# A change to a kernel

A Trainium2 kernel in raw Bass. Each change is traced through the code before it is run; then its result is given, and at the end why.

## The inputs

From the reference program:

~~~python
kernel_name = 'mk_xattn_ffn_d1_seqx_r2_d04bd8'
~~~

The reference program's inputs, by name, type and shape:

~~~text
x: float32 [4, 2048, 512]
ctx_768: float32 [4, 77, 384]
L0_xattn_Wq: float32 [512, 512]
L0_xattn_bq: float32 [512]
L0_xattn_Wk: float32 [384, 512]
L0_xattn_bk: float32 [512]
L0_xattn_Wv: float32 [384, 512]
L0_xattn_bv: float32 [512]
L0_xattn_Wo: float32 [512, 512]
L0_xattn_bo: float32 [512]
L0_ffn_expert_embeddings: float32 [8, 512]
L0_ffn_first_linear: float32 [8, 1024, 512]
L0_ffn_second_linear: float32 [8, 512, 1024]
~~~

## The kernel

This version passes the check below. Parts that the changes do not touch are left out, as marked.

~~~python
from contextlib import ExitStack
import numpy as np
import concourse.bass as bass
from concourse import mybir
F32 = mybir.dt.float32
F16 = mybir.dt.float16
BF16 = mybir.dt.bfloat16
I32 = mybir.dt.int32
U32 = mybir.dt.uint32
ALU = mybir.AluOpType
ACT = mybir.ActivationFunctionType
AX_X = mybir.AxisListType.X
RMAX = bass.bass_isa.ReduceOp.max
P = 128
SLAB = 212832
B, SEQ, D = 4, 2048, 512
N = B * SEQ
T = N // P
TG = 2
NG = T // TG
GW = TG * P
TPB = SEQ // P
# ... lines 23 to 26 left out
E, I, CAP = 8, 1024, 1024
# ... lines 28 to 34 left out
XO = 5
XR = 528
XB = [2, 2, 4, 8, 16, 16, 16]
# ... lines 38 to 43 stand in the diff
FROM_PE = "early tx q s pv o t2 lg pos inv w1p gT f1 f2"
FROM_ACT = ("kvf n1 hi kb0 xTh qf low e rs phi of x1T bend pick ex w1hi w2hi xn xhi hhi")
FROM_DVE = ("v zero amax scale fact bor lo kb1 own embc lns lna seed1 normv raw mx "
            "cl sm r xTl x1 l2s l2a seed2 lgc dd mask pm sx gd put pickv acc up idx w1x w2x w1y w1s w2s w1lo w2lo "
            "xlo hlo y gt gs")
FROM_POOL = "made vz allmax chain normp qlo olo pz pn plo n2p w1r w2r"
class Count:
    def __init__(self, sem):
        self.sem, self.n = sem, 0
    def up(self, ins):
# ... lines 54 to 56 left out
def steps(gen, n):
    for _ in range(n):
        next(gen, None)
def alternate(*gens):
    gens = list(gens)
    while gens:
        for gen in list(gens):
            try:
                next(gen)
            except StopIteration:
                gens.remove(gen)
def xattn_moe(nc, x, ctxT, wq, bq, wk, bk, wv, bv, wo, bo, embT, w1T, w2T, out, xrow):
    ctx = ExitStack()
    with ctx:
        slab = ctx.enter_context(nc.sbuf_tensor("slab", [P, SLAB], mybir.dt.uint8))
        base = nc.sbuf_base - SLAB
        place = [base]
        def size_of(shape, dt):
            return (int(np.prod(shape[1:])) * (2 if dt in (F16, BF16) else 4) + 31) // 32 * 32
        def sb(name, shape, dt):
            t = nc.alloc_sbuf_tensor_at(name, shape, dt, offset=place[0])
            place[0] += size_of(shape, dt)
            assert place[0] <= base + SLAB, (name, place[0] - base)
            return t
        identf = sb("identf", [P, P], F32)
        onesh = sb("onesh", [P, P], F16)
        trih = sb("trih", [P, P], F16)
        iota = sb("iota", [P, P], F32)
# ... lines 85 to 95 left out
        scr = sb("scr", [P, 64], F32)
        lim = sb("lim", [P, 8], F32)
        idx = sb("idx", [P, 64], I32)
        acc = sb("acc", [P, 64], F32)
        top = sb("top", [P, 64], F32)
        gix = sb("gix", [P, 64], I32)
# ... lines 102 to 108 left out
        vb = sb("vb", [P, B, 2, len(PAIRS), P], F16)
# ... lines 110 to 119 left out
        xs = sb("xs", [P, 2, D], F32)
# ... lines 121 to 145 left out
        lg = sb("lg", [P, RMAXN, E], F32)
# ... lines 147 to 155 left out
        mask = sb("mask", [P, RMAXN, E], F16)
        pm = sb("pm", [P, RMAXN, 2, E], F32)
        pk = sb("pk", [P, RMAXN, 2], F32)
        pi = sb("pi", [P, RMAXN, 2], I32)
        hc = sb("hc", [P, 2, RMAXN, 2], I32)
        hcf = sb("hcf", [P, RMAXN, 2], F32)
# ... lines 162 to 172 stand in the diff
        place[0] = early1 - size_of([P, 2, 4, I], F16)
        vsh = sb("vsh", [P, 2, B, D], F16)
        place[0] = oT_at
# ... lines 176 to 178 left out
        assert place[0] <= oT_end
        place[0] = ph_at
# ... lines 181 to 188 left out
        place[0] = early1
# ... lines 190 to 192 left out
        place[0] = early2
# ... lines 194 to 204 left out
        bT, bM = banks[0], banks[7]
        bS, bA = banks[1:5], banks[5:7]
# ... lines 207 to 211 left out
        S = {n: ctx.enter_context(nc.semaphore(n))
             for n in " ".join((LOADS, FROM_PE, FROM_ACT, FROM_DVE, FROM_POOL)).split() + rings}
# ... lines 214 to 224 left out
        VB = 16 * len(pieces)
        x_batch = [(sum(XB[:b]), sum(XB[:b + 1])) for b in range(len(XB))]
        r_span = [(sum(RG[:r]), sum(RG[:r + 1])) for r in range(len(RG))]
        span_of = [r for r, n in enumerate(RG) for _ in range(n)]
        in_dve = [n <= 8 for n in RG]
        hb, yb = banks[0:4], banks[4:8]
        amxs = {1: scr[:, 60:64], 2: amx[:, 0:4]}
        w_scale = lambda e, m: 4 + 2 * (m - 1) + e % 2
        xrow_in = {e: (e - 1) * 2 for e in range(1, E)}
        def kbv(b, a):
            return kb[:, (b + 1) % B, a, :, :].rearrange("p g (j k) -> p g j k", j=4)
# ... lines 236 to 238 left out
            return ps[:, 1 + 2 * half:3 + 2 * half, 0:GK].rearrange("p g (j k) -> p g j k", j=4)
        def four(a):
            return a.rearrange("p (g j) -> p g j", g=2)
# ... lines 242 to 252 stand in the diff
                        -3: range(22, 25), -2: range(25, 27), -1: range(27, 29), 0: range(29, 31),
                        1: range(31, 32)}[h]
# ... lines 255 to 261 left out
        def attention_done(eng):
            eng.wait_ge(S["sx"], len(RG))
# ... lines 264 to 266 left out
            eng.wait_ge(S["olo"], 2 * NG)
            eng.wait_ge(S["o"], T)
            eng.wait_ge(S["lg"], T)
            eng.wait_ge(S["ex"], len(RG))
            eng.wait_ge(S["pn"], T)
            eng.wait_ge(S["pT0"], 16 * NG)
            eng.wait_ge(S["pT1"], 16 * NG)
            eng.wait_ge(S["pv"], 2 * NG)
# ... lines 275 to 277 left out
        def sync(sp):
# ... lines 279 to 288 left out
            def load_s(t):
                if 4 <= t < T:
                    sp.wait_ge(S["lns"], t - 1)
                if 2 <= t < T:
                    sp.dma_start(xs[:, t % 2, :], x_t[t]).then_inc(S[f"l_s{t % 2}"], 16)
# ... lines 294 to 301 left out
            def store_s(R):
                t0, t1 = r_span[R]
                sp.wait_ge(S["gd"], R + 1)
                sp.dma_start(xrow.rearrange("(t p) c -> p t c", p=P)[:, t0:t1, D:XR],
                             stt[:, R % 2, 0:t1 - t0, :]).then_inc(S[f"st_s{R % 2}"], 16)
# ... lines 307 to 315 left out
            def values_place(b, k):
                if not (0 <= b < B and 0 <= k < len(pieces)):
                    return
                n, c, h, lo, hi = pieces[k]
                if k == 0:
                    sp.wait_ge(S["vz"], b + 1)
                    sp.wait_ge(S["lo"], 3)
                sp.dma_start(vb[lo - P * c:hi - P * c, b, :, n, (h % 4) * DH:(h % 4) * DH + DH],
                             vsh[lo - NKV * h:hi - NKV * h, :, b, DH * head_at(h):DH * (head_at(h) + 1)]
                             ).then_inc(S[f"vb{b}"], 16)
            def load_w(e, m):
                st, w, n = (stage1, w1T, 4) if m == 1 else (stage2, w2T, 8)
                if e:
                    sp.wait_ge(S[f"w{m}lo"], 4 * e)
                elif m == 1:
                    sp.wait_ge(S["pv"], 2 * ((B - 1) * TPB // TG))
                    sp.wait_ge(S["s"], (B - 1) * TPB)
# ... lines 333 to 410 left out
        def gpsimd(pool):
            chain = Count(S["chain"])
            def norm_pool(b):
                t0, t1 = x_batch[b]
# ... lines 415 to 423 left out
            def newton(v, y, h, o, times, done=None):
                for _ in range(times):
# ... lines 426 to 436 left out
                    ins = pool.tensor_tensor(o, h, y, ALU.mult)
# ... lines 438 to 442 left out
            def norm2_pool(R):
                n = RG[R]
                v, y, h, o = nw2[:, 0, 0:n], nw2[:, 1, 0:n], nw2[:, 2, 0:n], stt[:, R % 2, 0:n, 0]
                pool.wait_ge(S["seed2"], R + 1)
                yield from newton(v, y, h, y, 2)
                yield from newton(v, y, h, o, 1, "n2p")
# ... lines 449 to 458 left out
            def p_norm(t):
                if not 0 <= t < T:
                    return
                if t < 2:
                    pool.wait_ge(S["kb0"], 4)
                    pool.wait_ge(S["kb1"], 4)
                    pool.wait_ge(S["lo"], 3)
# ... lines 466 to 474 left out
            def all_max(n, order):
                pool.wait_ge(S["amax"], order)
                pool.partition_all_reduce(scr[:, 10 + n:11 + n], scr[:, n:n + 1], P, RMAX).then_inc(S["allmax"], 1)
            def weight_max(e, m):
                n = w_scale(e, m)
                pool.wait_ge(S[f"w{m}x"], e + 1)
                pool.partition_all_reduce(scr[:, 10 + n:11 + n], scr[:, n:n + 1], P, RMAX).then_inc(S[f"w{m}r"], 1)
# ... lines 482 to 514 left out
            for b in range(B):
                pool.memset(vb[:, b].rearrange("p a c k -> p (a c k)").bitcast(F32), 0.0).then_inc(S["vz"], 1)
# ... lines 517 to 522 left out
            first = iter(())
            second = iter(())
            for h in range(-8, T):
                G, half = divmod(h, 2)
                Q, part = divmod(h + 9, 2)
                if h == -7:
# ... lines 529 to 536 stand in the diff
                q_lo(Q, 2 * part)
                steps(first, 3)
                o_lo(G + 1, half)
                q_lo(Q, 2 * part + 1)
                steps(first, 9)
                steps(second, 2)
                p_lo(h + 5)
            attention_done(pool)
            pool.wait_ge(S["idx"], 2)
# ... lines 546 to 565 left out
        def scalar(act):
# ... lines 567 to 570 left out
            def values_copy(b):
                act.wait_ge(S["early"], 6 + b)
                act.copy(vf[0:NKV, b, :], bS[2 + b % 2][0:NKV, :]).then_inc(S["kvf"], 1)
# ... lines 574 to 590 left out
            def tx_hi(t):
# ... lines 592 to 597 left out
                act.copy(xnT[:, G % 2, 0:4, j * P:(j + 1) * P],
                         bT[:, :].rearrange("p (k n) -> p k n", k=4)).then_inc(S["xTh"], 1)
            def q_hi(G, g):
# ... lines 601 to 606 left out
                if G >= 2 and g == 0:
                    act.wait_ge(S["s"], TG * (G - 1))
# ... lines 609 to 613 left out
            def s_min(t):
                if 0 <= t < T:
                    act.wait_ge(S["cl"], 2 * t + 2)
                    act.activation(sd[:, t % SDB, :], sd[:, t % SDB, :], ACT.Relu, scale=-1.0).then_inc(S["low"], 1)
            def s_exp(t):
# ... lines 619 to 623 left out
                act.activation(sd[:, t % SDB, :], sd[:, t % SDB, :], ACT.Exp, scale=lim[:, 4:5]).then_inc(S["e"], 1)
            def r_scale(t):
                if 0 <= t < T:
                    act.wait_ge(S["r"], t + 1)
                    act.activation(rr[:, t % 2, :], rr[:, t % 2, :], ACT.Copy, scale=PSC).then_inc(S["rs"], 1)
# ... lines 629 to 637 left out
            def o_hi(G, half):
                if not 0 <= G < NG:
                    return
                n = 2 * G + half
                if n == 0:
                    act.wait_ge(S["lo"], 4)
                if G >= 2 and half == 0:
                    act.wait_ge(S["o"], TG * (G - 1))
                act.wait_ge(S["pv"], n + 1)
                src = bA[1 if 2 * G + half >= TAIL + 2 else 0][:, :]
                act.copy(o_both(G, 0, half), src)
                if n >= 2:
                    act.wait_ge(S["olo"], n - 1)
                act.copy(parto[:, half, :], src).then_inc(S["of"], 1)
            def t2_copy(t):
                if not 0 <= t < T:
                    return
                if t:
                    act.wait_ge(S["lg"], t)
                act.wait_ge(S["t2"], t + 1)
                act.copy(x1T[:, :, :].rearrange("p k n -> p (k n)"), bT[:, :]).then_inc(S["x1T"], 1)
            def second_exp(R):
                n = RG[R]
                act.wait_ge(S["dd"], R + 1)
                act.activation(ex[:, 0:n], dd[:, 0:n], ACT.Exp).then_inc(S["ex"], 1)
            def onehot(G):
                t0 = TG * G
# ... lines 665 to 672 stand in the diff
                for j in range(TG):
# ... lines 674 to 685 stand in the diff
            def w_hi(e, m, k):
                n = w_scale(e, m)
                st = stage1 if m == 1 else stage2
                if k == 0:
                    if e > 1:
                        act.wait_ge(S[f"f{m}"], f1_count(e - 2, 15) if m == 1 else 8 * (e - 1))
                    act.wait_ge(S[f"w{m}s"], e + 1)
                act.activation(w_parts(e, m, k)[0], st[:, k * 1024:(k + 1) * 1024], ACT.Copy,
                               scale=scr[:, 40 + n:41 + n]).then_inc(S[f"w{m}hi"], 1)
# ... lines 695 to 709 left out
            def h_hi(e, n, part=None):
                half, ic = divmod(n, 8)
                f = f1_count(e, n, part)
                first, count = (4 * half, 4) if part is None else (4 * half + 2 * part, 2)
# ... lines 714 to 723 left out
            act.wait_ge(S["scale"], 1)
            act.wait_ge(S["l_wq"], 16)
            act.activation(flat3(wqh[:, 0]), flat3(wqf[:, :, :]), ACT.Copy, scale=sq).then_inc(S["hi"], 1)
            tx_hi(0)
            act.wait_ge(S["scale"], 2)
            act.activation(ksh[:, 0, :], flat3(kf[:, :, :]), ACT.Copy, scale=sk).then_inc(S["hi"], 1)
# ... lines 730 to 744 left out
            act.wait_ge(S["scale"], 3)
            act.wait_ge(S["lo"], 1)
            act.activation(flat3(vsh[0:NKV, 0]), flat3(vf[0:NKV, :, :]), ACT.Copy, scale=sv[0:NKV]
                           ).then_inc(S["hi"], 1)
            ones = iter(())
# ... lines 750 to 757 stand in the diff
                tx_hi(h + 11)
                if h in (20, 36, 52):
                    second_exp((h - 20) // 16)
                s_exp(h + 6)
                steps(ones, 1)
                r_scale(h + 5)
                q_hi(Q, 2 * part)
                if h == -6:
                    act.wait_ge(S["scale"], 4)
                    act.activation(flat3(woh[:, 0]), flat3(wof[:, :, :]), ACT.Copy, scale=so).then_inc(S["hi"], 1)
                o_hi(G + 1, half)
                t2_copy(h)
                q_hi(Q, 2 * part + 1)
                steps(ones, 1)
# ... lines 772 to 796 stand in the diff
                    act.wait_ge(S["xn"], s)
                    turn_first(s - 1)
            attention_done(act)
            for n in range(8):
# ... lines 801 to 804 left out
                elif n % 2:
# ... lines 806 to 822 left out
        def tensor(pe):
            free = {"T": None, "A0": None, "A1": None, "M": None}
# ... lines 825 to 843 left out
            def tx(t):
                if not 0 <= t < T:
                    return
                if free["T"]:
                    pe.wait_ge(*free["T"])
# ... lines 849 to 853 left out
            def t2(t):
                if not 0 <= t < T:
                    return
                if free["T"]:
                    pe.wait_ge(*free["T"])
# ... lines 859 to 863 left out
            def q_mm(G, g):
                if not 0 <= G < NG:
                    return
                if G == 0 and g == 0:
                    pe.wait_ge(S["lo"], 1)
                if g == 0:
                    pe.wait_ge(S["xTl"], TG * G + TG)
                if free["A1"]:
                    pe.wait_ge(*free["A1"])
# ... lines 873 to 900 left out
            def pv_mm(G, half, n=0):
# ... lines 902 to 904 left out
                if half == 0:
                    pe.wait_ge(S["pT0"], 16 * (G + 1))
                    pe.wait_ge(S["pT1"], 16 * (G + 1))
                    if G % (TPB // TG) == 0:
                        pe.wait_ge(S[f"vb{b}"], VB)
                if free[f"A{n}"]:
                    pe.wait_ge(*free[f"A{n}"])
# ... lines 912 to 927 left out
            def o_mm(t):
# ... lines 929 to 931 left out
                if t == 0:
                    pe.wait_ge(S["l_b3"], 48)
                    pe.wait_ge(S["lo"], 4)
                if free["A0"]:
                    pe.wait_ge(*free["A0"])
# ... lines 937 to 945 left out
            def logits(t):
                if not 0 <= t < T:
                    return
                R = span_of[t]
# ... lines 950 to 952 left out
                if free["M"]:
                    pe.wait_ge(*free["M"])
# ... lines 955 to 959 left out
                ins.then_inc(S["lg"], 1)
                if t + 1 == r_span[R][1]:
                    free["M"] = S["lgc"], R + 1
            def rank(R):
                n = RG[R]
                pos = bM[:, 128:128 + n * E].rearrange("p (j e) -> p j e", j=n)
                pe.wait_ge(S["mask"], R + 1)
                if R:
                    pe.wait_ge(S["pm"], R)
                if free["M"]:
                    pe.wait_ge(*free["M"])
                pe.matmul(pos, trih[:, :], mask[:, 0:n, :], start=True, stop=False)
                for j in range(n - 1):
                    pe.matmul(pos[:, j + 1:, :], onesh[:, :],
                              mask[:, j:j + 1, :].to_broadcast([P, n - 1 - j, E]), start=False, stop=False)
# ... lines 975 to 994 stand in the diff
                    pe.wait_ge(S["x1"], T)
                if s >= 4:
                    pe.wait_ge(S["xlo"], s - 3)
# ... lines 998 to 1004 stand in the diff
                ins.then_inc(S["gT"], 1)
            def ffn1(e, n, part=None):
                half, ic = divmod(n, 8)
                f = f1_count(e, n, part)
                first, count = (4 * half, 4) if part is None else (4 * half + 2 * part, 2)
                z = (f - 1) % 4
                cols, wide = slice(first * P, (first + count) * P), count * P
# ... lines 1012 to 1017 left out
                elif f == 2:
                    pe.wait_ge(S["cl"], 2 * T)
                if n % 8 == 0:
                    if e == 0:
                        pe.wait_ge(S["xlo"], first + count)
# ... lines 1023 to 1047 left out
            pe.matmul(bM[:, P:P + TPB], trih[:, :], onesh[:, 0:TPB], start=True, stop=True).then_inc(S["early"], 1)
# ... lines 1049 to 1059 left out
            for k in range(4):
                ins = pe.matmul(bM[:, 0:E], onesf[:, :], embs[:, k, :], start=(k == 0), stop=(k == 3))
            ins.then_inc(S["early"], 1)
            tx(2)
            for h in range(-8, TAIL):
                G, half = divmod(h, 2)
# ... lines 1066 to 1072 stand in the diff
                pv_mm(G + 1, half)
                s_mm(h + 7)
                t2(h)
                q_mm(Q, 2 * part + 1)
                logits(h)
                if h in (21, 37, 53):
                    rank((h - 21) // 16)
            for h in range(TAIL, T):
                G, half = divmod(h, 2)
                H = inverted_at(h)
                pv_mm(G + 1, half, 1)
                o_mm(h)
# ... lines 1085 to 1106 stand in the diff
                ffn1(0, n, 0)
                if n == 0:
                    turn_first(2)
                elif n % 2:
# ... lines 1111 to 1117 left out
        def vector(dve):
            v = Count(S["v"])
            def then(ins):
                return v.up(ins)
# ... lines 1122 to 1143 left out
            def norm1(b):
                t0, t1 = x_batch[b]
# ... lines 1146 to 1149 left out
                dve.wait_ge(S["lna"], t1)
# ... lines 1151 to 1167 left out
            def scale_of(n, k, order, least=2.0 ** -100):
# ... lines 1169 to 1179 left out
                dve.reciprocal(scr[:, 40 + n:41 + n], scr[:, 50 + n:51 + n]).then_inc(S["scale"], 1)
# ... lines 1181 to 1247 left out
            def s_max(t, half):
# ... lines 1249 to 1251 left out
                dve.tensor_reduce(four(raw), scores(half), AX_X, ALU.max).then_inc(S["raw"], 1)
# ... lines 1253 to 1258 left out
            def s_sub(t, half):
# ... lines 1260 to 1262 left out
                dve.scalar_tensor_tensor(
# ... lines 1264 to 1266 left out
                    ALU.max, ALU.subtract).then_inc(S["cl"], 1)
            def score(t):
                if 0 <= t < T:
                    s_max(t, 0)
                    s_max(t, 1)
                    s_lim(t, 0)
                    s_lim(t, 1)
                    s_sub(t, 0)
                    s_sub(t, 1)
            def s_sum(t, half):
                if not 0 <= t < T:
                    return
                if half == 0:
                    dve.wait_ge(S["e"], t + 1)
                hs = slice(8 * half, 8 * half + 8)
                dve.tensor_reduce(sm[:, t % 2, hs], heads(t)[:, hs, :], AX_X, ALU.add).then_inc(S["sm"], 1)
            def s_recip(t):
                if not 0 <= t < T:
                    return
                if t >= 2:
                    dve.wait_ge(S["pn"], t - 1)
                dve.wait_ge(S["sm"], 2 * t + 2)
                dve.reciprocal(rr[:, t % 2, :], sm[:, t % 2, :]).then_inc(S["r"], 1)
            def residual(t):
                if not 0 <= t < T:
                    return
                slot = t % XO
                if t == 0:
                    dve.wait_ge(S["fact"], 3)
                    dve.wait_ge(S["l_b3"], 48)
                if t >= XO:
                    dve.wait_ge(S["t2"], t - XO + 1)
                    dve.wait_ge(S[f"st{slot}"], 32 * (t // XO))
                dve.wait_ge(S[f"l_r{t % RT}"], 16 * (t // RT + 1))
                dve.wait_ge(S["o"], t + 1)
                dve.scalar_tensor_tensor(x1[:, slot, :], bA[0][:, :], co, xr[:, t % RT, :], ALU.mult,
                                         ALU.add).then_inc(S["x1"], 1)
            def ln2_stats(t):
                if not 0 <= t < T:
                    return
                dve.wait_ge(S["x1"], t + 1)
                dve.bn_stats(st6b[:, t % 4, :], x1[:, t % XO, :]).then_inc(S["l2s"], 1)
            def ln2_aggr(t):
                if not 0 <= t < T:
# ... lines 1311 to 1325 stand in the diff
                    dve.wait_ge(S["made"], 5)
                dve.wait_ge(S["l2a"], t1)
                then(dve.tensor_scalar(vv, mv2[:, t0:t1, 1], EPS, None, ALU.add))
# ... lines 1329 to 1333 left out
                ins = dve.tensor_scalar(y.bitcast(I32), y.bitcast(I32), -1.0, float(0x5F3759DF), ALU.mult, ALU.add)
                if in_dve[R]:
                    then(ins)
                    yield
                    yield from newton(vv, y, h, o)
# ... lines 1339 to 1344 stand in the diff
                    if j % 4 == 3:
                        yield
                dve.wait_ge(S["v"], k)
                for j in range(n):
                    k = then(dve.max_index(ix[:, j, :], m8[:, j, :], lg[:, j, :]))
# ... lines 1350 to 1353 left out
                if not in_dve[R]:
# ... lines 1355 to 1368 left out
            def choice(R):
# ... lines 1370 to 1378 left out
                dve.tensor_tensor(mask[:, 0:n, :], oh[:, 0:n, 0, :], oh[:, 0:n, 1, :],
                                  ALU.add).then_inc(S["mask"], 1)
# ... lines 1381 to 1396 left out
                dve.tensor_tensor(stt[:, R % 2, 0:n, 2:2 + E], own_pm[:, :, 0, :], own_pm[:, :, 1, :],
                                  ALU.add).then_inc(S["gd"], 1)
# ... lines 1399 to 1402 left out
            def ranking(R):
                n = RG[R]
                pos = bM[:, 128:128 + n * E].rearrange("p (j e) -> p j e", j=n)
                dve.wait_ge(S["v"], v.n)
                dve.wait_ge(S["pos"], R + 1)
                then(dve.tensor_tensor(cumh[:, :], cumh[:, :], cumr[:, :], ALU.add))
                dve.tensor_tensor(pm[:, 0:n, 0, :], oh[:, 0:n, 0, :], pos, ALU.mult)
                dve.tensor_tensor(pm[:, 0:n, 1, :], oh[:, 0:n, 1, :], pos, ALU.mult).then_inc(S["pm"], 1)
                yield
                dve.wait_ge(S["pm"], R + 1)
                k = then(dve.tensor_reduce(pk[:, 0:n, :], pm[:, 0:n, :, :], AX_X, ALU.add))
                yield
                dve.wait_ge(S["v"], k)
                k = then(dve.tensor_scalar(pi[:, 0:n, :], pk[:, 0:n, :], -1.0, None, ALU.add))
                yield
                dve.wait_ge(S["v"], k)
                then(dve.tensor_scalar(hc[:, 1, 0:n, :], pi[:, 0:n, :], 7, None, ALU.bitwise_and))
# ... lines 1420 to 1426 stand in the diff
                yield
                dve.wait_ge(S["v"], v.n)
                dve.scalar_tensor_tensor(colf[:, R % 2, 0:n, :], ef[:, 0:n, :], 8.0, hcf[:, 0:n, :], ALU.mult,
                                         ALU.add).then_inc(S["sx"], 1)
                yield
            def value(G):
# ... lines 1433 to 1442 stand in the diff
                t0 = TG * G
                R = span_of[t0]
                j0 = t0 - r_span[R][0]
# ... lines 1446 to 1466 stand in the diff
                dve.wait_ge(S[f"l_w{m}"], 16 * (e + 1))
                for k in range(4):
                    j = then(dve.tensor_reduce(amxs[m][:, k:k + 1], st[:, k * 1024:(k + 1) * 1024], AX_X, ALU.max,
                                               apply_absolute_value=True))
                    yield
                dve.wait_ge(S["v"], j)
                dve.tensor_reduce(scr[:, n:n + 1], amxs[m], AX_X, ALU.max).then_inc(S[f"w{m}x"], 1)
                yield
            def first_max():
# ... lines 1476 to 1482 stand in the diff
                                  ALU.bitwise_and).then_inc(S["w1y"], 1)
                yield
# ... lines 1485 to 1491 stand in the diff
                    dve.wait_ge(S[f"w{m}r"], e if m == 1 else e + 1)
                k = then(dve.tensor_scalar(mm.bitcast(I32), r.bitcast(I32), 0x7F800000, None, ALU.bitwise_and))
                dve.wait_ge(S["v"], k)
                k = then(dve.tensor_scalar(mm, mm, 2.0 ** -100, 2.0 ** -5, ALU.max, ALU.mult))
                dve.wait_ge(S["v"], k)
                dve.tensor_copy(scr[:, 50 + n:51 + n], mm)
                dve.reciprocal(scr[:, 40 + n:41 + n], mm).then_inc(S[f"w{m}s"], 1)
            def w_lo(e, m, k):
                n = w_scale(e, m)
                st = stage1 if m == 1 else stage2
                hi, lo = w_parts(e, m, k)
                dve.wait_ge(S[f"w{m}hi"], 4 * e + k + 1)
                dve.scalar_tensor_tensor(lo, st[:, k * 1024:(k + 1) * 1024], scr[:, 40 + n:41 + n], hi, ALU.mult,
                                         ALU.subtract).then_inc(S[f"w{m}lo"], 1)
# ... lines 1506 to 1521 left out
            def gate_scale(e):
# ... lines 1523 to 1526 left out
                dve.tensor_scalar(gs[:, e % 2, :], gate[:, e % 2, :], scr[:, 50 + n1:51 + n1],
                                  scr[:, 50 + n2:51 + n2], ALU.mult, ALU.mult).then_inc(S["gs"], 1)
            def h_lo(e, n, part=None):
                half, ic = divmod(n, 8)
                f = f1_count(e, n, part)
                first, count = (4 * half, 4) if part is None else (4 * half + 2 * part, 2)
# ... lines 1533 to 1536 left out
            def y_row(e, s):
# ... lines 1538 to 1543 left out
                dve.scalar_tensor_tensor(ys[:, s % 4, :], yb[s % 4][:, :], gs[:, e % 2, s:s + 1], og[:, s, :],
                                         ALU.mult, ALU.add).then_inc(S["y"], 1)
            dve.memset(scr[:, :], 0.0)
            dve.memset(cumh[:, :], 0.0)
            dve.memset(acc[:, :], 0.0).then_inc(S["zero"], 1)
# ... lines 1549 to 1552 left out
            first = norm1(0)
# ... lines 1554 to 1559 left out
            dve.wait_ge(S["scale"], 1)
# ... lines 1561 to 1563 left out
            dve.scalar_tensor_tensor(flat3(wqh[:, 1]), flat3(wqf[:, :, :]), sq, flat3(wqh[:, 0]), ALU.mult,
                                     ALU.subtract).then_inc(S["lo"], 1)
# ... lines 1566 to 1570 left out
            dve.scalar_tensor_tensor(ksh[:, 1, :], flat3(kf[:, :, :]), sk, ksh[:, 0, :], ALU.mult,
                                     ALU.subtract).then_inc(S["lo"], 1)
            alternate(norm1(1), factors())
            dve.wait_ge(S["lo"], 2)
# ... lines 1575 to 1583 left out
            alternate(scale_of(2, 4, 3, 2.0 ** -50))
            ln1_stats(6)
            ln1_stats(7)
            alternate(norm1(2))
            dve.wait_ge(S["hi"], 3)
            dve.scalar_tensor_tensor(flat3(vsh[0:NKV, 1]), flat3(vf[0:NKV, :, :]), sv[0:NKV], flat3(vsh[0:NKV, 0]),
                                     ALU.mult, ALU.subtract).then_inc(S["lo"], 1)
            route = iter(())
# ... lines 1592 to 1610 stand in the diff
                s_recip(h + 5)
                tx_lo(h + 11)
                steps(route, 1)
# ... lines 1614 to 1621 stand in the diff
                if h in (-6, 1, 17, 33):
                    steps(norm1({-6: 3, 1: 4, 17: 5, 33: 6}[h]), 9)
# ... lines 1624 to 1626 left out
                if h == -7:
                    dve.wait_ge(S["early"], 10)
                    dve.tensor_scalar(embm[:, :], bM[:, 0:E], -1.0 / D, None, ALU.mult).then_inc(S["embc"], 1)
                    alternate(scale_of(3, 5, 4, 2.0 ** -50))
                    dve.wait_ge(S["embc"], 1)
                    dve.tensor_tensor(embc[:, :, :], embs[:, :, :], embm[:, :].unsqueeze(1).to_broadcast([P, 4, E]),
                                      ALU.add).then_inc(S["embc"], 1)
                if h == -6:
                    dve.wait_ge(S["scale"], 4)
                    dve.tensor_scalar(co, isv, iso, 1.0 / PSC, ALU.mult, ALU.mult).then_inc(S["fact"], 1)
                if h == -5:
                    dve.wait_ge(S["hi"], 4)
                    dve.scalar_tensor_tensor(flat3(woh[:, 1]), flat3(wof[:, :, :]), so, flat3(woh[:, 0]), ALU.mult,
                                             ALU.subtract).then_inc(S["lo"], 1)
                if h == -4:
                    alternate(bias_rows())
# ... lines 1643 to 1693 stand in the diff
            for n in range(8):
                h_lo(0, n, 0)
                if n == 0:
                    turn_first(2)
                elif n % 2:
# ... lines 1699 to 1774 left out
~~~

## The check

Each version is built for the chip and then run in the instruction-level simulator with its race detector on. The run must end, and the outputs must be finite and agree with the reference within bounds. A version can fail by a data race, a semaphore race, a deadlock, NaN or inf, wrong values, a read of memory that it has not written, or a refusal by the build. The simulator fills memory that was never written with NaN and refuses most reads of bytes that still belong to an earlier tile. The race detector takes semaphore waits and drains, with what follows from them, as order. Queue order serves between TensorE's matmuls and transposes, except in the row-tile case below; on another engine it does not order a compute instruction's write after an earlier compute instruction's read, whatever the distance. It also counts as data races, when nothing orders them, two engines on one PSUM bank and 32-partition quadrant, reads included; two matmuls from different row tiles of one tiling mode into one bank and quadrant; and two Pool instructions in which different Q7 cores both read or both write the same 16 partitions, the cores being counted from each operand's start partition. A wait on an engine's compute instruction covers its earlier compute instructions. Most reads of SBUF or PSUM bytes last written under another tensor's name are refused, padding included.

## Change 1, to the kernel above

~~~diff
--- before.py
+++ after.py
@@ -38,6 +38,7 @@
 RG = [16, 16, 16, 12, 4]
 RMAXN = 16
 TAIL = 55
+LAST = 24
 PAIRS = [(g, c) for g in range(4) for c in range(GK * g // P, (GK * (g + 1) - 1) // P + 1)]
 PASSES = ((0, 0), (1, 0), (0, 1))
 LOADS = "l_k l_wq l_v l_wo l_em l_b3 l_w1 l_w2"
@@ -162,11 +163,11 @@
         stt = sb("stt", [P, 2, RMAXN, XR - D], F32)
         rowf = sb("rowf", [P, 2, RMAXN, 2], F32)
         colf = sb("colf", [P, 2, RMAXN, 2], F32)
-        pick = sb("pick", [P, 2, TG, 2, P], F16)
-        place[0] -= 2048
+        pick = sb("pick", [P, 4, TG, 2, P], F16)
+        place[0] -= 4096
         onesf = sb("onesf", [P, P], F32)
-        place[0] += 1536
-        put = sb("put", [P, 2, TG, 2, 64], F16)
+        place[0] += 3584
+        put = sb("put", [P, 4, TG, 2, 64], F16)
         place[0] = early1 - size_of([P, 2, 4, I], F16)
         wqf = sb("wqf", [P, 4, D], F32)
         vf = sb("vf", [P, B, D], F32)
@@ -242,11 +243,14 @@
         def o_both(G, a, half):
             return oT[:, G % 2, a, 2 * half:2 * half + 2, :].rearrange("p g n -> p (g n)")
         def ones_at(h):
-            if 24 <= h < 56 and h % 2 == 0:
-                return h // 2 - 12
-            return h - 40 if 56 <= h < 64 else None
+            if 24 <= h < 56:
+                return [h // 2 - 12] if h % 2 == 0 else []
+            return [2 * h - 96, 2 * h - 95] if 56 <= h < 60 else []
         def inverted_at(h):
-            return ones_at(h - 2) if h <= 56 and h % 2 == 0 else ones_at(h - 1) if h > 56 else None
+            return ones_at(h - 2) if h <= 56 else ones_at(h - 1)
+        vector_ones = lambda G: G >= 16 and G % 2 == 1 and G not in (29, 31) or G == 30
+        act_ones = [G for G in range(NG) if not vector_ones(G)]
+        dve_ones = [G for G in range(NG) if vector_ones(G)]
         def stats_at(h):
             if h < 2:
                 return {-8: range(8, 11), -7: range(11, 14), -6: range(14, 16), -5: range(16, 19), -4: range(19, 22),
@@ -529,8 +533,10 @@
                     all_max(3, 4)
                 if h in (-5, 2, 18, 34):
                     first = norm_pool({-5: 3, 2: 4, 18: 5, 34: 6}[h])
-                if h in (16, 32, 48, 60):
-                    second = norm2_pool({16: 0, 32: 1, 48: 2, 60: 3}[h])
+                if h in (16, 32, 48, 61):
+                    second = norm2_pool({16: 0, 32: 1, 48: 2, 61: 3}[h])
+                if h == 61:
+                    steps(second, 99)
                 p_norm(h + 5)
                 steps(first, 4)
                 steps(second, 2)
@@ -665,8 +671,8 @@
                 R = span_of[t0]
                 j0 = t0 - r_span[R][0]
                 act.wait_ge(S["sx"], R + 1)
-                if G >= 2:
-                    act.wait_ge(S["inv"], G - 1)
+                if G >= 4:
+                    act.wait_ge(S["inv"], G - 3)
                 if G == 0:
                     act.wait_ge(S["own"], 2)
                     act.wait_ge(S["early"], 10)
@@ -674,12 +680,12 @@
                     row = rowf[:, R % 2, j0 + j, :]
                     n = (t0 + j) % TPB
                     for k in range(2):
-                        ins = act.activation(pick[:, G % 2, j, k, :], iota[:, :], ACT.Abs, scale=-1.0,
+                        ins = act.activation(pick[:, G % 4, j, k, :], iota[:, :], ACT.Abs, scale=-1.0,
                                              bias=row[:, k:k + 1])
                     ins.then_inc(S["bend"], 1)
                     yield
-                    wide = pick[:, G % 2, j].rearrange("p k n -> p (k n)")
-                    act.wait_ge(S["bend"], t0 + j + 1)
+                    wide = pick[:, G % 4, j].rearrange("p k n -> p (k n)")
+                    act.wait_ge(S["bend"], TG * act_ones.index(G) + j + 1)
                     act.activation(wide, wide, ACT.Relu, scale=own[:, n:n + 1],
                                    bias=local[:, n:n + 1]).then_inc(S["pick"], 1)
                     yield
@@ -750,8 +756,7 @@
             for h in range(-8, TAIL):
                 G, half = divmod(h, 2)
                 Q, part = divmod(h + 9, 2)
-                H = ones_at(h)
-                if H is not None:
+                for H in ones_at(h):
                     ones = onehot(H)
                 ln1_apply(h + 12)
                 s_min(h + 6)
@@ -772,25 +777,32 @@
                 p_hi(h + 5)
             for h in range(TAIL, T):
                 G, half = divmod(h, 2)
-                H = ones_at(h)
-                if H is not None:
-                    ones = onehot(H)
-                o_hi(G + 1, half)
                 s_min(h + 6)
                 s_exp(h + 6)
+                o_hi(G + 1, half)
                 r_scale(h + 5)
+                if h == 62:
+                    second_exp(3)
                 t2_copy(h)
                 p_hi(h + 5)
-                steps(ones, 4)
-            second_exp(3)
-            act.wait_ge(S["lo"], 3)
-            for b in range(B):
-                act.wait_ge(S[f"vb{b}"], VB)
-            for k in range(4):
-                w_hi(0, 1, k)
-            for H in range(24, 30):
-                steps(onehot(H), 4)
+                if h == 55:
+                    steps(ones, 4)
+                for H in ones_at(h):
+                    if H in act_ones:
+                        steps(onehot(H), 4)
+                if h == 62:
+                    act.wait_ge(S["lo"], 3)
+                    for b in range(B):
+                        act.wait_ge(S[f"vb{b}"], VB)
+                    for k in range(3):
+                        w_hi(0, 1, k)
+            steps(onehot(24), 4)
+            steps(onehot(26), 4)
+            steps(onehot(28), 4)
             second_exp(4)
+            steps(onehot(29), 4)
+            w_hi(0, 1, 3)
+            steps(onehot(31), 4)
             for s in range(3):
                 norm_row(0, s)
                 if s:
@@ -975,20 +987,27 @@
                 pe.matmul(pos, onesh[:, :], cumh[:, :].unsqueeze(1).to_broadcast([P, n, E]), start=False,
                           stop=True).then_inc(S["pos"], 1)
                 free["M"] = S["pm"], R + 1
-            def invert(G):
-                late = span_of[TG * G] == len(RG) - 1
-                if late:
-                    pe.wait_ge(S["pickv"], G - 29)
-                else:
-                    pe.wait_ge(S["pick"], TG * G + TG)
-                pe.wait_ge(S["put"], G + 1)
-                if free["M"]:
-                    pe.wait_ge(*free["M"])
-                for i, (j, k) in enumerate([(j, k) for j in range(TG) for k in range(2)]):
-                    ins = pe.matmul(bM[:, 256:320], pick[:, G % 2, j, k, :], put[:, G % 2, j, k, :], start=(i == 0),
-                                    stop=(i == 2 * TG - 1))
-                ins.then_inc(S["inv"], 1)
-                free["M"] = S["acc"], G + 1
+            def invert(groups):
+                last = groups[0] >= LAST
+                slots = bS[1][:, 0:64] if last else bM[:, 256:320]
+                for G in groups:
+                    if vector_ones(G):
+                        pe.wait_ge(S["pickv"], dve_ones.index(G) + 1)
+                    else:
+                        pe.wait_ge(S["pick"], TG * (act_ones.index(G) + 1))
+                    pe.wait_ge(S["put"], G + 1)
+                    if last and G == LAST:
+                        pe.wait_ge(S["cl"], 2 * T)
+                    elif not last and free["M"]:
+                        pe.wait_ge(*free["M"])
+                        free["M"] = None
+                    first, end = (LAST, NG - 1) if last else (groups[0], groups[-1])
+                    for i, (j, k) in enumerate([(j, k) for j in range(TG) for k in range(2)]):
+                        ins = pe.matmul(slots, pick[:, G % 4, j, k, :], put[:, G % 4, j, k, :],
+                                        start=(G == first and i == 0), stop=(G == end and i == 2 * TG - 1))
+                    ins.then_inc(S["inv"], 1)
+                if not last:
+                    free["M"] = S["acc"], groups[-1] + 1
             def turn_first(s):
                 z = (s + 1) % 4
                 if s == 0:
@@ -998,7 +1017,8 @@
                 elif z == 0:
                     pe.wait_ge(S["cl"], 2 * T)
                 elif z == 3:
-                    pe.wait_ge(S["acc"], NG)
+                    pe.wait_ge(S["pm"], len(RG))
+                    pe.wait_ge(S["acc"], LAST)
                 pe.wait_ge(S["xn"], s + 1)
                 for k in range(4):
                     ins = pe.transpose(yb[z][:, k * P:(k + 1) * P], xg[:, s, k * P:(k + 1) * P], identf[:, :])
@@ -1066,7 +1086,7 @@
                 Q, part = divmod(h + 9, 2)
                 H = inverted_at(h)
                 o_mm(h)
-                if H is not None:
+                if H:
                     invert(H)
                 tx(h + 11)
                 q_mm(Q, 2 * part)
@@ -1085,22 +1105,23 @@
                 s_mm(h + 7)
                 if h > TAIL:
                     logits(h - 1)
-                if H is not None:
+                if H:
                     invert(H)
                 t2(h)
+                if h == 60:
+                    pe.wait_ge(S["cl"], 2 * T)
+                    pe.wait_ge(S["w1x"], 1)
+                    pe.transpose(bS[0][0:1, 0:P], scr[:, 4:5], identf[:, :]).then_inc(S["w1p"], 1)
+                if h == 61:
+                    pe.wait_ge(S["w1y"], 1)
+                    pe.matmul(bS[0][:, 0:1], xs[0:1, 0, 0:P], scr[0:1, 14:15], start=True,
+                              stop=True).then_inc(S["w1p"], 1)
+                if h == 62:
+                    rank(3)
             logits(T - 1)
-            invert(23)
-            pe.wait_ge(S["w1x"], 1)
-            pe.wait_ge(*free["T"])
-            pe.transpose(bT[0:1, 0:P], scr[:, 4:5], identf[:, :]).then_inc(S["w1p"], 1)
-            pe.wait_ge(S["w1y"], 1)
-            pe.matmul(bT[:, 0:1], xs[0:1, 0, 0:P], scr[0:1, 14:15], start=True, stop=True).then_inc(S["w1p"], 1)
-            rank(3)
-            for H in range(24, 28):
-                invert(H)
+            invert([24, 25, 26, 27])
             rank(4)
-            for H in range(28, NG):
-                invert(H)
+            invert([28, 29, 30, 31])
             turn_first(0)
             turn_first(1)
             for n in range(8):
@@ -1311,15 +1332,10 @@
                     return
                 dve.wait_ge(S["l2s"], t + 1)
                 dve.bn_aggr(mv2[:, t, :], st6b[:, t % 4, :]).then_inc(S["l2a"], 1)
-            def routing(R):
+            def second_norms(R):
                 t0, t1 = r_span[R]
                 n = t1 - t0
                 vv, y, h, o = nw2[:, 0, 0:n], nw2[:, 1, 0:n], nw2[:, 2, 0:n], stt[:, R % 2, 0:n, 0]
-                two = lambda a: a[:, 0:n, :].rearrange("p j k -> p (j k)")
-                dve.wait_ge(S["lg"], t1)
-                dve.tensor_copy(lg[:, 0:n, :], bM[:, 0:n * E].rearrange("p (j e) -> p j e", j=n)
-                                ).then_inc(S["lgc"], 1)
-                yield
                 if R >= 2:
                     dve.wait_ge(S[f"st_s{R % 2}"], 16 * (R // 2))
                 if R == 0:
@@ -1339,6 +1355,18 @@
                 else:
                     ins.then_inc(S["seed2"], 1)
                     yield
+            def routing(R):
+                t0, t1 = r_span[R]
+                n = t1 - t0
+                two = lambda a: a[:, 0:n, :].rearrange("p j k -> p (j k)")
+                if in_dve[R]:
+                    yield from second_norms(R)
+                dve.wait_ge(S["lg"], t1)
+                dve.tensor_copy(lg[:, 0:n, :], bM[:, 0:n * E].rearrange("p (j e) -> p j e", j=n)
+                                ).then_inc(S["lgc"], 1)
+                yield
+                if not in_dve[R]:
+                    yield from second_norms(R)
                 dve.wait_ge(S["lgc"], R + 1)
                 for j in range(n):
                     k = then(dve.max(m8[:, j, :], lg[:, j, :]))
@@ -1420,7 +1448,7 @@
                 then(dve.tensor_scalar(hc[:, 0, 0:n, :], pi[:, 0:n, :], 3, None, ALU.arith_shift_right))
                 yield
                 if R >= 2:
-                    dve.wait_ge(S["pick"], r_span[R - 2][1])
+                    dve.wait_ge(S["pick"], TG * sum(TG * G < r_span[R - 2][1] for G in act_ones))
                 dve.wait_ge(S["v"], v.n)
                 k = then(dve.tensor_copy(hcf[:, 0:n, :], hc[:, 1, 0:n, :]))
                 then(dve.tensor_copy(rowf[:, R % 2, 0:n, :], hc[:, 0, 0:n, :]))
@@ -1433,10 +1461,10 @@
                 R = span_of[TG * G]
                 j0 = TG * G - r_span[R][0]
                 col = colf[:, R % 2, j0:j0 + TG, :].rearrange("p j k -> p (j k)")
-                if G >= 2:
-                    dve.wait_ge(S["inv"], G - 1)
+                if G >= 4:
+                    dve.wait_ge(S["inv"], G - 3)
                 dve.wait_ge(S["sx"], R + 1)
-                dve.tensor_tensor(put[:, G % 2].rearrange("p j k n -> p (j k) n"),
+                dve.tensor_tensor(put[:, G % 4].rearrange("p j k n -> p (j k) n"),
                                   iota[:, 0:64].unsqueeze(1).to_broadcast([P, 2 * TG, 64]),
                                   col.unsqueeze(2).to_broadcast([P, 2 * TG, 64]), ALU.is_equal).then_inc(S["put"], 1)
             def late_onehot(G):
@@ -1446,21 +1474,28 @@
                 for j in range(TG):
                     row = rowf[:, R % 2, j0 + j, :]
                     for k in range(2):
-                        ins = dve.tensor_scalar(pick[:, G % 2, j, k, :], iota[:, :], row[:, k:k + 1],
+                        ins = dve.tensor_scalar(pick[:, G % 4, j, k, :], iota[:, :], row[:, k:k + 1],
                                                 local[:, (t0 + j) % TPB:(t0 + j) % TPB + 1], ALU.is_equal, ALU.mult)
                 ins.then_inc(S["pickv"], 1)
-            def add_slots(G):
-                b = G * TG // TPB
-                if G and G % (TPB // TG) == 0:
+            def add_slots(groups):
+                b = groups[0] * TG // TPB
+                if groups[0] and groups[0] % (TPB // TG) == 0:
                     dve.wait_ge(S["up"], b)
-                dve.wait_ge(S["inv"], G + 1)
-                dve.tensor_tensor(acc[:, :], bM[:, 256:320], acc[:, :], ALU.add).then_inc(S["acc"], 1)
+                dve.wait_ge(S["inv"], groups[-1] + 1)
+                dve.tensor_tensor(acc[:, :], bM[:, 256:320], acc[:, :], ALU.add).then_inc(S["acc"], len(groups))
             def next_batch(G):
                 if (G + 1) * TG % TPB == 0 and G < NG - 1:
                     dve.wait_ge(S["acc"], G + 1)
                     k = then(dve.tensor_scalar(top[:, :], acc[:, :], 0.0, float(SEQ), ALU.is_gt, ALU.mult))
                     dve.wait_ge(S["v"], k)
                     dve.tensor_tensor(acc[:, :], acc[:, :], top[:, :], ALU.add).then_inc(S["up"], 1)
+            def last_slots():
+                dve.wait_ge(S["inv"], NG)
+                dve.wait_ge(S["v"], v.n)
+                dve.scalar_tensor_tensor(idx[:, :], bS[1][:, 0:64], -1.0, top[:, :], ALU.mult,
+                                         ALU.add).then_inc(S["idx"], 1)
+                dve.wait_ge(S["idx"], 1)
+                dve.tensor_scalar(gix[:, :], idx[:, :], float(N - 1), None, ALU.min).then_inc(S["idx"], 1)
             def weight_max(e, m):
                 st = stage1 if m == 1 else stage2
                 n = w_scale(e, m)
@@ -1476,7 +1511,7 @@
                 one, r0 = xs[0:1, 0, 0:P], scr[0:1, 14:15]
                 dve.memset(one, 1.0)
                 dve.wait_ge(S["w1p"], 1)
-                k = then(dve.tensor_reduce(r0, bT[0:1, 0:P], AX_X, ALU.max))
+                k = then(dve.tensor_reduce(r0, bS[0][0:1, 0:P], AX_X, ALU.max))
                 yield
                 dve.wait_ge(S["v"], k)
                 dve.tensor_scalar(r0.bitcast(I32), r0.bitcast(I32), 0x7F800000, None,
@@ -1485,7 +1520,7 @@
             def weight_scale(e, m):
                 n = w_scale(e, m)
                 first = e == 0 and m == 1
-                r, mm = bT[:, 0:1] if first else scr[:, 10 + n:11 + n], scr[:, 20 + n:21 + n]
+                r, mm = bS[0][:, 0:1] if first else scr[:, 10 + n:11 + n], scr[:, 20 + n:21 + n]
                 if first:
                     dve.wait_ge(S["w1p"], 2)
                 else:
@@ -1592,19 +1627,17 @@
             weights = iter(())
             for h in range(-8, T):
                 H = inverted_at(h)
-                if h in (16, 32, 48, 60):
-                    route = routing({16: 0, 32: 1, 48: 2, 60: 3}[h])
+                if h in (16, 32, 48):
+                    route = routing({16: 0, 32: 1, 48: 2}[h])
                     steps(route, 1)
                 if h in (20, 36, 52):
                     route = choice((h - 20) // 16)
                 if h in (22, 38, 54):
                     route = ranking((h - 22) // 16)
                     steps(route, 1)
-                if h == 57:
-                    weights = weight_max(0, 1)
                 s_sum(h + 5, 0)
                 residual(h)
-                if H is not None and h < TAIL:
+                if H:
                     add_slots(H)
                 s_sum(h + 5, 1)
                 steps(route, 1)
@@ -1614,8 +1647,8 @@
                 ln2_stats(h)
                 steps(route, 1)
                 ln2_aggr(h)
-                if H is not None and h < TAIL:
-                    next_batch(H)
+                if H:
+                    next_batch(H[-1])
                 steps(route, 1)
                 for t in stats_at(h):
                     ln1_stats(t)
@@ -1643,51 +1676,62 @@
                 if h in (19, 21, 23, 35, 37, 39, 51, 53, 55):
                     steps(route, 99)
                 score(h + 7)
-                if H is not None and h >= TAIL:
+                for H in ones_at(h):
+                    value(H)
+            for h in range(TAIL, T):
+                H = inverted_at(h)
+                if h == 60:
+                    route = routing(3)
+                if h == 62:
+                    route = choice(3)
+                if h == 63:
+                    steps(route, 99)
+                    steps(ranking(3), 99)
+                s_sum(h + 5, 0)
+                s_sum(h + 5, 1)
+                s_recip(h + 5)
+                score(h + 7)
+                residual(h)
+                ln2_stats(h)
+                ln2_aggr(h)
+                if h in (55, 60, 61, 62):
+                    steps(route, {55: 99, 60: 10, 61: 99, 62: 4}[h])
+                if H:
                     add_slots(H)
-                    next_batch(H)
-                H = ones_at(h)
-                if H is not None:
+                    next_batch(H[-1])
+                for H in ones_at(h):
                     value(H)
-                steps(weights, 1)
-            steps(route, 99)
+                    if H in dve_ones:
+                        late_onehot(H)
+                if h == 57:
+                    weights = weight_max(0, 1)
+                    steps(weights, 2)
+                if h == 58:
+                    steps(weights, 9)
+                if h == 61:
+                    alternate(first_max())
+                if h == 62:
+                    weight_scale(0, 1)
+                    dve.wait_ge(S["up"], 3)
+                    then(dve.tensor_scalar(top[:, :], acc[:, :], -1.0, float(N), ALU.mult, ALU.add))
             last = routing(4)
-            steps(last, 1)
-            add_slots(23)
-            next_batch(23)
-            alternate(first_max(), choice(3))
-            weight_scale(0, 1)
+            value(24)
+            value(25)
+            late_onehot(25)
+            value(26)
+            steps(last, 99)
+            value(27)
+            steps(choice(4), 99)
+            late_onehot(27)
+            value(28)
+            value(29)
+            steps(ranking(4), 99)
+            value(30)
+            value(31)
+            late_onehot(30)
+            last_slots()
             for k in range(4):
                 w_lo(0, 1, k)
-            steps(ranking(3), 99)
-            value(24)
-            value(25)
-            add_slots(24)
-            steps(last, 4)
-            value(26)
-            add_slots(25)
-            steps(last, 4)
-            value(27)
-            add_slots(26)
-            steps(last, 4)
-            value(28)
-            add_slots(27)
-            steps(last, 99)
-            value(29)
-            steps(choice(4), 99)
-            steps(ranking(4), 99)
-            add_slots(28)
-            value(30)
-            late_onehot(30)
-            add_slots(29)
-            value(31)
-            late_onehot(31)
-            add_slots(30)
-            add_slots(31)
-            dve.wait_ge(S["acc"], NG)
-            dve.tensor_scalar(idx[:, :], acc[:, :], -1.0, float(N), ALU.mult, ALU.add).then_inc(S["idx"], 1)
-            dve.wait_ge(S["idx"], 1)
-            dve.tensor_scalar(gix[:, :], idx[:, :], float(N - 1), None, ALU.min).then_inc(S["idx"], 1)
             steps(weight_max(0, 2), 9)
             turn_first(0)
             turn_first(1)
~~~

### Trace

1. The hunks in order.
- Constants: `LAST = 24`.
- SBUF: `pick` goes from 2 to 4 slots (2048 to 4096 bytes) and `put` from 1024 to 2048 bytes; `onesf` still lies on the start of `pick`.
- Schedule: `ones_at` and `inverted_at` return lists; `act_ones` and `dve_ones` split the groups.
- Pool: `norm2_pool(3)` moves from h=60 to h=61.
- ACT: slot `G % 4`, the `bend` count by `act_ones`, a new tail order, `w_hi` moved.
- PE: `invert(groups)`, with the last batch accumulated in `bS[1][:, 0:64]`; the `w1p` products go to `bS[0]`; `rank(3)` at h=62.
- DVE helpers: `second_norms` split out; the `pick` wait recounted; `add_slots(groups)` adds `len(groups)` to `acc`; `last_slots` added; `bT` becomes `bS[0]` for the first weight scale.
- DVE main: branches taken out of the first loop, a second loop `for h in range(TAIL, T)` added, and a rewritten tail.

2. Space and names. The old layout advances 2048, back 2048, 512 for `onesf`, then 1536. The new one advances 4096, back 4096, 512, then 3584. `put` therefore starts right after `pick`, and the growth is 3072 bytes. The `SLAB` total cannot be formed from the printed lines. `onesf` covers the first 512 bytes of `pick`, all in slot 0, first written by `onehot(0)` after `act.wait_ge(S["early"], 10)`. The last printed `onesf` matmul raises `early`, so the reuse is ordered.

3. The schedule by hand. h=24 gives [0], h=54 gives [15], h=55 gives []. h=56 gives [16, 17], h=57 [18, 19], h=58 [20, 21], h=59 [22, 23], and from 60 on []. `inverted_at(56)` = `ones_at(54)` = [15]; `inverted_at(57)` = `ones_at(56)` = [16, 17]; `inverted_at(60)` = [22, 23]. Every group below 24 appears once.

4. The split. `vector_ones` is true for 17, 19, 21, 23, 25, 27 and 30. `act_ones` begins 0..16, so `act_ones.index(16)` is 16 and its pick wait is 34. `dve_ones.index(17)` is 0, so PE waits `pickv` ≥ 1 for group 17. The recounted wait in `ranking(3)` counts the groups below 16, which is 32 picks, all made by ACT. Counts agree.

5. Slot reuse. `onehot` and `value` wait `inv` ≥ G-3 for G ≥ 4, which means group G-4 was consumed. Group 16 waits for 13 and group 17 for 14; the inversions of 12 and 13 ran at h=50 and h=52. `late_onehot` follows `value` on DVE, so `value`'s `inv` wait also covers the `pick` slot.

6. Does the `bM` traffic close on PE? At h=57 `logits(56)` runs before `invert([16, 17])`. `logits(56)` waits `free["M"]` and sets it to None, and `invert` then leaves `acc` ≥ 18 for the next user. `add_slots([16, 17])` adds 2 to `acc`, reaching 18. The arithmetic is consistent, provided DVE reaches that add.

7. Bank reuse. `bS[0]` and `bS[1]` are banks 1 and 2. The PE writes to them wait `cl` ≥ 2T, after the last score reads. DVE's read of `bS[0]` waits `w1p`, and the second matmul waits `w1y`, raised after that read through `v`. No unordered pair appears here.

8. Now the DVE loops. The hunk at 1592 carries `for h in range(-8, T):` as an unchanged context line. It is followed by the added line `for h in range(TAIL, T):` after the first loop's body. ACT and PE print `for h in range(-8, TAIL)` for their first loops. Does DVE therefore run h=55..63 twice? The hunk counts decide: 19 old lines match the printed lines with the `range(-8, T)` line as context, so it is not altered. The first DVE loop does run through 63.

9. First loop, h=55. `inverted_at(55)` and `ones_at(55)` are empty, and the route is finished by `if h in (... 53, 55): steps(route, 99)`, so `sx` reaches 3.
First loop, h=56. `add_slots([15])` waits `inv` ≥ 16; group 15 is an ACT group, inverted by PE at h=56, so it passes. The loop ends with `for H in ones_at(h): value(H)`, giving `value(16)` and `value(17)`. No `late_onehot` is called in this body.

10. First loop, h=57. `residual(57)` waits `o` ≥ 58; PE's `o_mm(57)` precedes its `invert`, so it passes. Then `if H: add_slots(H)` with H = [16, 17] runs `dve.wait_ge(S["inv"], 18)`.
PE at h=57 runs `invert([16, 17])`. Group 16 needs 34 picks, which ACT gives at h=56 through `if H in act_ones: steps(onehot(H), 4)`; `inv` becomes 17. Group 17 runs `pe.wait_ge(S["pickv"], 1)`.

11. Who raises `pickv`? Only `ins.then_inc(S["pickv"], 1)` in `late_onehot`. Its calls are in the second DVE loop, under `if H in dve_ones`, and in the tail after it. Both come after the first loop in DVE's program. Could ACT supply group 17? It skips it, and `onehot` raises `pick`, not `pickv`. Thus DVE waits for `inv` = 18 from PE, while PE waits for `pickv` = 1 from a later DVE instruction. A queue cannot pass its own wait, so the cycle is closed.

12. Does anything fail before it? Through h=54 the loop bodies keep their order of waits, with one-element lists and `len(groups)` = 1. `rank(0..2)` and `logits` still wait `free["M"]`. The 4-slot buffers only loosen waits already counted in step 5. Were the cycle absent, the second loop would repeat `residual(55)` and `score` and raise `x1` and `cl` past their counts; that lies behind the stop.

13. Weighing. The cycle at h=57 depends on no timing: each of the two waits has one source, and each source sits behind the other wait. The space total stays unseen, and a refusal there is only possible. The forecast is a deadlock: DVE at `add_slots([16, 17])` against PE at `pickv` ≥ 1.

Verdict before the run: it deadlocks (chance of passing: 3 in 100).

### Result

The version deadlocked.

~~~text
DeadlockException: Deadlock detected!
simulate(): machine quiescent with 14 timeline(s) still parked — deadlock:
  Core 0: DVE waits for PE, PE waits for DVE.
  Core 0: DVE is stuck at I-21878 (EventSemaphore, just before kernel.py:1485): inv (Sem117) is 17 and must be >= 18. PE I-15333 (Matmult, kernel.py:1006) would add 1, but comes 4 instructions after I-15329, where PE is stuck; 14 more instructions would add to it.
  Core 0: PE is stuck at I-15329 (EventSemaphore, just before kernel.py:1006): pickv (Sem173) is 0 and must be >= 1. DVE I-22045 (TensorScalarPtr, kernel.py:1477) wo
~~~

## Trying a fix

Steps 8 to 11 found it: DVE's `inv` is 17 of 18 in `add_slots([16, 17])`; PE's `pickv` is 0 of 1. The cut message names DVE I-22045, in the unreached second loop. The first DVE loop must end at `TAIL`, which also removes step 12's repeats.

~~~diff
--- before.py
+++ after.py
@@ -1626,5 +1626,5 @@
             route = iter(())
             weights = iter(())
-            for h in range(-8, T):
+            for h in range(-8, TAIL):
                 H = inverted_at(h)
                 if h in (16, 32, 48):
~~~

DVE now enters the second loop at h=55, so `late_onehot(17)` runs at h=56, before `add_slots([16, 17])` at h=57. Every score and residual is issued once. Recounting the tail gives 24 for `acc`, 7 for `pickv` and 32 for `inv` with no further cycle. The risk is a hidden race in the reordered tail or in left-out lines; the space total already passed the build. A pass is likely. Chance of passing: 88 in 100.

The patched version passed the check.

The run confirms the new bound and passes with the rest of the change kept; the patched version was not run on a chip. The patch cures the fault: DVE leaves its first loop after h=54, as ACT and PE do. It adds no wait and gives up no overlap or part of the change. The printed code shows no other place to mend. The 4-slot buffers, the batched inversions and the rewritten tail passed together; no run tested any of them alone.

## Why change 1 failed

A wait cannot be met by an instruction behind it on an engine that is itself held by that wait. This follows from the code's in-order queues and the run. A chip would hang too, since the Trainium skill's page on debugging hangs lists unsatisfiable semaphore waits as a cause. Before the change, only groups 30 and 31 needed `pickv`, and DVE issued each `late_onehot` before that group's `add_slots`.

The trace in hindsight. Steps 8 to 11 decided it and hold: the untouched loop header, the call `add_slots([16, 17])`, and `pickv` raised only by later DVE instructions.

Step 4's counts hold as well. The wait for 34 picks is not in the message, but `inv` at 17 means that group 16 had passed it.

Step 2 left the space total open because lines are left out. The failing version ran in the simulator, so the build had accepted the space.

Step 12 named a second consequence, repeated `residual` and `score` with counts raised too far. No run reached it, and the patched version lacks it because the loops no longer overlap.

To carry over. When a loop is split so that its tail moves into a second loop, check each engine's first loop bound for overlap, and check that the increment another engine needs is issued before the wait that depends on that engine.
